# Random-feature linear attention followed by a top-two routed mixture of experts

A Trainium2 kernel in raw Bass, and a series of changes to it. Each change is traced through the code, then its result is given.

Eight batches of 512 rows pass through `body`, in 16 units each, on PE, ACT, DVE and Pool. PE forms the angles in a ring of three `ang` slots, DVE rounds them, ACT takes the sines, and DVE and Pool share the squares by `POOL_SQ`; PE then builds the key-value product and the attention output in the two `misc` PSUM banks. In the same units the previous batch is normalized, its top two experts are chosen, the rows are ranked per expert, and Pool scatters them into `routed_dram` with indirect DMAs. After the bodies, `tile_steps` runs 71 expert tiles while the last batch's routing is finished. Engines are ordered by counting semaphores, whose thresholds are constants or of the form `per * b + off`.

## The inputs

The reference program's inputs, by name, type and shape:

~~~text
L0_attn_x: float32 [8, 512, 128]
L0_attn_proj_mat: float32 [8, 128]
L0_attn_Wq: float32 [128, 128]
L0_attn_bq: float32 [128]
L0_attn_Wk: float32 [128, 128]
L0_attn_bk: float32 [128]
L0_attn_Wv: float32 [128, 128]
L0_attn_bv: float32 [128]
L0_attn_Wo: float32 [128, 128]
L0_attn_bo: float32 [128]
L0_ffn_W1: float32 [8, 128, 512]
L0_ffn_b1: float32 [8, 512]
L0_ffn_W2: float32 [8, 512, 128]
L0_ffn_b2: float32 [8, 128]
L0_ffn_Wr: float32 [128, 8]
L0_ffn_br: float32 [8]
~~~

## The kernel

This version passes the check below. Parts that the changes do not touch are left out, as marked.

~~~python
import math
from contextlib import ExitStack
import concourse.bass as bass
from concourse import mybir
F32 = mybir.dt.float32
U32 = mybir.dt.uint32
BF16 = mybir.dt.bfloat16
F32R = mybir.dt.float32r
F16 = mybir.dt.float16
ALU = mybir.AluOpType
ACT = mybir.ActivationFunctionType
AX = mybir.AxisListType
P = 128
BATCH, LEN = 8, 512
LT = LEN // P
TILES = BATCH * LT
HEADS, DH = 16, 8
HG = 4
G = HEADS // HG
PADH = P // G
FEAT = 128
PARTS = 2
SPL = PARTS * PARTS
BO_PARTS = 3
PADW = PADH + DH
STK = SPL * G * DH
EXP, HID, HT = 8, 512, 4
UC = 1024
UNITS = 2 * HG * G * LEN // UC
HALF = UNITS // 2
RING = 3
KV_STEP = [4, 5, 6, 7, 8, 9, 10, 11]
KV_LAST = [5, 5, 6, 7, 8, 9, 10, 11]
N_WLOADS = 12
N_SETUP = 4
BO_STEPS = 10
POOL_SQ = (1, 3, 4, 6, 8, 10, 12)
TURN = 1.0 / (2.0 * math.pi * math.sqrt(DH))
MAGIC = 12582912.0
TWO_PI = 6.2831850051879883
EPS = 1e-5
KV_SCALE = 1.0 / FEAT
MAGIC_LAST = 0.5 - 1.0 / 256
TOPK = 2
ROWS = BATCH * LEN
REGION = ROWS + P
XW = P + 3
N_TILES = 72
RUN = 71
UNROLL = 8
RING_X = UNROLL
QUAD = UNROLL // 2
AHEAD = 2
SEND_LAG = 3
AT_W1, AT_B2, AT_B1 = HID, 2 * HID, 2 * HID + P
WROW = AT_B1 + HT
W_RING = 4
NOW = WROW - AT_W1
EARLY_TILES = 40
EARLY_BATCHES = 6
BIAS_E = EXP // 2
ADDS_ON_DVE = (0, 1, 2, 3, 5, 15, 16, 24, 25, 26, 27, 28, 29, 30, 31, 32)
SENDS_AT = 24
READS_AT = 4
SUMS_ON_PE = (4, 6, 7)
LAST_CUT = 3
def slot(phase, u):
    return (UNITS * phase + u) % RING
def before(u, pool):
    return sum((x in POOL_SQ) == pool for x in range(u))
def build(nc, x, proj, Wq, bq, Wk, bk, Wv, bv, Wo, bo, W1, b1, W2, b2, Wr, br,
          c_ident, c_negi, c_mask, c_iota, c_base, c_tile, c_tri, c_tok, c_pad, out):
    parts_dram = nc.dram_tensor("parts_dram", [BATCH, 2, PARTS, P, LEN], F32).ap()
    routed_dram = nc.dram_tensor("routed_dram", [(EXP + 1) * REGION, XW], F32).ap()
    expert_dram = nc.dram_tensor("expert_dram", [TOPK * ROWS + N_TILES * P, P], F32).ap()
# ... lines 76 to 78 left out
    with ctx:
        def sb(name, shape, dt=F32):
            return ctx.enter_context(nc.sbuf_tensor(name, shape, dt))
        def sem(name):
            return ctx.enter_context(nc.semaphore(name))
# ... lines 84 to 155 left out
        def take(n):
            free_at[0] += n
            return fflat[:, free_at[0] - n:free_at[0]]
# ... lines 159 to 174 left out
        def cut(n):
            table_at[0] += n
            return tflat[:, table_at[0] - n:table_at[0]]
# ... lines 178 to 190 left out
        ang = ctx.enter_context(nc.psum_tensor("ang", [P, 3, UC], F32))
        misc = ctx.enter_context(nc.psum_tensor("misc", [P, 2, 512], F32))
# ... lines 193 to 218 left out
        def wait(eng, name, per, b, off):
            sm = s[name] if isinstance(name, str) else name
            if isinstance(b, int):
                if per * b + off > 0:
                    eng.wait_ge(sm, per * b + off)
            else:
                eng.wait_ge(sm, b * per + off)
        def hold(eng, name, per, b, off):
            wait(eng, name, per, b, off)
            if not isinstance(b, int):
                eng.sem_inc(s["held"], 1)
# ... lines 230 to 235 left out
        def back(i, r, n):
            return (i, r - n) if r >= n else (i - 1, r - n + UNROLL)
        def dense(pads):
            return pads.rearrange("p n (a w) -> p n a w", a=HG)[:, :, :, 0:DH]
        tile8 = [P, LT, EXP]
        def sum_parts(n):
            return (slice(0, LAST_CUT), slice(LAST_CUT, LT)) if n == BATCH - 1 else (slice(0, LT),)
        def sum_at(n, part):
            bank = banks[SUMS_ON_PE.index(n) + (part.start > 0)]
            return bank[:, part.start * P:part.stop * P]
# ... lines 246 to 250 left out
        def over(v, shape):
            return v.broadcast_to(shape)
        def tile_steps(steps):
            for n in range(RUN + SEND_LAG):
                steps(n, *divmod(n, UNROLL))
        def entries(engine, table, i, most):
            cols = table[0:1, i * UNROLL:(i + 1) * UNROLL] if isinstance(i, int) \
                else table[0:1, bass.ds(i * UNROLL, UNROLL)]
            return nc.values_load_multi_w_load_instructions(cols, engines=[engine], min_val=0, max_val=most)[1]
        def entry(engine, n):
            return nc.values_load_multi_w_load_instructions(tab_e[0:1, n:n + 1], engines=[engine], min_val=0,
                                                            max_val=EXP - 1)[1][0]
        def expert(x_e):
            return experts[:, bass.ds(x_e, 1), :].rearrange("p a n -> p (a n)")
        def sequences(body):
            for b in range(BATCH):
                body(b, b % RING)
        def split(eng, b, side):
            wait(eng, "kq"[side] + "_ev", 1, b, 1)
            eng.tensor_tensor(parts[:, side, 1, :], qk_f[:, side, :], parts[:, side, 0, :].bitcast(F32), ALU.subtract)\
                .then_inc(s["split"], 1)
        def x_of(b):
            return x_all[:, b * LT:(b + 1) * LT, :]
        @block.sync
        def _(sp):
# ... lines 276 to 286 left out
            def write(b, side):
# ... lines 288 to 290 left out
                hold(sp, "parts_out", 32, b, 16 * side + 16)
            def read(b, side, hg):
                hold(sp, "angles", UNITS, b, HALF * side + 2 * hg + 2 - UNITS)
                rows = parts_dram[b, side].rearrange("i (d h) n -> (i d) (h n)", d=DH)
                src = rows[:, hg * G * LEN:(hg + 1) * G * LEN].rearrange("r (g n) -> r g n", g=G)
                half = PARTS * DH * G
                for j in range(PARTS):
                    sp.dma_start(stk[j * half:(j + 1) * half, side, hg, :].bitcast(F32), src).then_inc(stk_in[side][hg], 16)
            def at_unit(b, u):
                hold(sp, "angles", UNITS, b, u + 1)
            def load_x(b):
                sp.dma_start(x_of(b), x_rows[b]).then_inc(x_rows_in[b], 16)
# ... lines 303 to 386 left out
        def _(pe):
# ... lines 388 to 390 left out
            pe.transpose(raw_bank[0][:, P:P + 2], bqk_p[:, :], ident[0:2, 0:2]).then_inc(s["raw_T"], 1)
            def x_T(b, *free):
                pe.wait_ge(x_rows_in[b], 16)
                if free:
                    wait(pe, *free)
                for t in range(LT):
                    mm = pe.transpose(misc[:, 0, t * P:(t + 1) * P], x_of(b)[:, t, :], ident[:, :])
                mm.then_inc(s["xT_mm"], 1)
            def project(side, bank, b, *free):
                wait(pe, "xT_ev", 1, b, 1)
                wait(pe, *free)
                pe.matmul(misc[:, bank, :], wT[:, side, :], xT[:, :], start=True, stop=True)\
                    .then_inc(s["kq"[side] + "_mm"], 1)
            def v_product(b, bank, *free):
                wait(pe, *free)
                for t in range(LT):
                    mm = pe.matmul(misc[:, bank, t * P:(t + 1) * P], xT[:, t * P:(t + 1) * P], wT[:, 2, :],
                                   start=True, stop=True)
                mm.then_inc(s["v_mm"], 1)
# ... lines 410 to 424 left out
            def first_heads(i):
                if i == 0:
                    pe.wait_ge(s["sel_ok"], 1)
                    pe.wait_ge(s["raw_ev"], 2)
                    pe.wait_ge(s["k_ev"], 1)
                else:
                    pe.wait_ge(s["split"], 1)
                mm = pe.matmul(sel_out, sel[:, i, :], parts[:, 0, i, :], start=(i == 0), stop=(i == PARTS - 1))
                if i == PARTS - 1:
                    mm.then_inc(s["sel_mm"], 1)
            def angles(b, ph, u):
# ... lines 436 to 440 left out
                elif half == 0:
                    wait(pe, stk_in[side][hg], 16 * PARTS, b, 16 * PARTS)
                wait(pe, "sines", UNITS, b, u - RING + 1)
                a = ang[:, slot(ph, u), :]
# ... lines 445 to 462 left out
            def squared(b, u):
                wait(pe, "sq_v", UNITS - len(POOL_SQ), b, before(u + 1, False))
                wait(pe, "sq_p", len(POOL_SQ), b, before(u + 1, True))
            def kv_product(b, u, *free):
                hg, half = u // 2, u % 2
                squared(b, u)
                if u == 0:
                    wait(pe, "v_ev", 1, b, 1)
                    wait(pe, *free)
                for t in range(2):
                    for g in range(G):
                        at = (t * G + g) * FEAT
                        mm = pe.matmul(misc[32 * g:32 * g + 32, 0, 0:2 * FEAT].rearrange("p (a m) -> p a m", a=2),
                                       v_pad[:, 2 * half + t, g, hg * PADH:(hg + 1) * PADH],
                                       feats[:, u, :, at:at + FEAT],
                                       start=(u == 0 and t == 0), stop=(u == HALF - 1 and t == 1),
                                       skip_group_check=True)
                mm.then_inc(s["kvT_mm"], 1)
            def v_total(b, *free):
                wait(pe, *free)
                pe.matmul(misc[:, 1, P:P + 2], wT[:, 2, :], x_sum[:, b % 2, :], start=True, stop=True,
                          skip_group_check=True).then_inc(s["v_sum_mm"], 1)
            def kv_turn(b):
                wait(pe, "kvT_ev", 1, b, 1)
                for a in range(2):
                    mm = pe.transpose(misc[:, 0, a * P:(a + 1) * P], kvT[:, a, :], ident[:, :])
                mm.then_inc(s["kv_mm"], 1)
            def out_product(b, hg, a, *free):
                u = HALF + 2 * hg
                if a == 0:
                    wait(pe, "sines", UNITS, b, u + 2)
                else:
                    squared(b, u + 1)
                if hg == 0 and a == 0:
                    wait(pe, "kv_ev", 1, b, 1)
                    wait(pe, *free)
                for g in range(G):
                    mm = pe.matmul(misc[32 * g:32 * g + 32, 1, :], kv_pad[:, a, g, hg * PADH:(hg + 1) * PADH],
                                   feats[:, 2 * hg + g // 2, a, (g % 2) * LEN:(g % 2 + 1) * LEN],
                                   start=(hg == 0 and a == 0), stop=(hg == HG - 1 and a == 1),
                                   skip_group_check=True)
                if a == 1:
                    mm.then_inc(s["out_mm"], 1)
            def wo_product(b):
                wait(pe, "out_ev", 1, b, 1)
                pe.wait_ge(s["bo_ok"], BO_STEPS)
                pe.matmul(misc[:, 1, :].rearrange("p (t d) -> p t d", t=LT), ones_3[:, :],
                          bo_3[:, :].unsqueeze(1).broadcast_to([2 * PADH + 1, LT, P]),
# ... lines 511 to 514 left out
                mm.then_inc(s["wo_mm"], 1)
            def rows_T(b, *free):
                wait(pe, "xn_ok", 1, b, 1)
                wait(pe, *free)
                for t in range(LT):
                    mm = pe.transpose(misc[:, 1, t * P:(t + 1) * P], rows_s[:, t, 0:P], ident[:, :])
                mm.then_inc(s["xr_mm"], 1)
            def logits(b, *free):
                wait(pe, "xr_ev", 1, b, 1)
                wait(pe, *free)
                for t in range(LT):
                    mm = pe.matmul(misc[:, 1, t * EXP:(t + 1) * EXP], xr_T[:, t * P:(t + 1) * P], wr_s[:, :],
                                   start=True, stop=True)
                mm.then_inc(s["lg_mm"], 1)
            def ranks(b, *free):
                wait(pe, "picked", 1, b, 1)
                wait(pe, *free)
                o = misc[:, 1, :]
                n = LT * EXP
                pe.matmul(o[:, 0:n], tri[:, :], picks[:, :], start=True, stop=False, skip_group_check=True)
                for t in range(1, LT):
                    pe.matmul(o[:, t * EXP:n], ones_b[:, :], picks[:, 0:n - t * EXP],
                              start=False, stop=False, skip_group_check=True)
                for t in range(LT):
                    mm = pe.matmul(o[:, n:n + EXP], ones_b[:, :], picks[:, t * EXP:(t + 1) * EXP],
                                   start=False, stop=(t == LT - 1), skip_group_check=True)
                mm.then_inc(s["rk_mm"], 1)
            def bias_partial(h, *free):
                pe.wait_ge(s["w2_in"], 16 * EXP)
                pe.wait_ge(s["b1_ok"], 1)
                wait(pe, *free)
                for x_e in range(h * BIAS_E, (h + 1) * BIAS_E):
                    at = (x_e % BIAS_E) * P
# ... lines 548 to 552 left out
                mm.then_inc(s["bp_mm"], 1)
            def bias_final(h, *free):
                pe.wait_ge(s["bp_ev"], h + 1)
                wait(pe, *free)
                pe.matmul(misc[:, 1, :], part_32[:, :].broadcast_to([P, P]), bias_part[h], start=True, stop=True)\
                    .then_inc(s["b2_mm"], 1)
            def body(b, ph):
                first = isinstance(b, int) and b == 0
                last = isinstance(b, int) and b == BATCH - 1
                for u in range(UNITS):
                    angles(b, ph, u)
                    if not (first and u == 0):
                        reduce_turns(b, ph, u - 1)
                    if u == 0 and not first:
                        out_product(b - 1, 2, 0)
                    if last and u == 0:
                        bias_partial(0, "v_ev", 1, b, 1)
                    if u == 1 and not last:
                        x_T(b + 1, *(("q_ev", 1, b, 1) if first else ("v_ev", 1, b, 1)))
                    if first and u == 3:
                        wo_turn()
                    if u == 1 and not first:
                        out_product(b - 1, 2, 1)
                    if u == 2 and not first:
                        out_product(b - 1, 3, 0)
                    if u == 3 and not first:
                        out_product(b - 1, 3, 1)
                    if last and u in (6, 7):
                        bias_final(u - 6, *(("y_ok", 1, b, 0) if u == 6 else ("b2_ok", 1, 0, 1)))
                    if last and u == 2:
                        bias_partial(1, "bp_ev", 1, 0, 1)
                    for step in (k for k, at in enumerate(KV_LAST if last else KV_STEP) if at == u):
                        kv_product(b, step, *(("raw_ev", 1, b, 3) if first else ("bp_ev", 1, 0, 2) if last
                                                             else ("xT_ev", 1, b, 2)))
                    if u == 4 and not first:
                        wo_product(b - 1)
                    if u == 6 and not last:
                        project(0, 1, b + 1, *(("v_ev", 1, b, 1) if first else ("y_ok", 1, b, 0)))
                    if u == 7 and not last:
                        project(1, 1, b + 1, "k_ev", 1, b, 2)
                    if u == 8 and not first:
                        rows_T(b - 1, *(("b2_ok", 1, 0, 2) if last else ("q_ev", 1, b, 2)))
                    if u == 9:
                        v_total(b, *(("q_ev", 1, b, 2) if first else ("xr_ev", 1, b, 0)))
                        if not first:
                            logits(b - 1, "xr_ev", 1, b, 0)
                    if u == 12:
                        kv_turn(b)
                        if not first:
                            ranks(b - 1, "lg_ok", 1, b, 0)
                    if u == 13:
                        out_product(b, 0, 0, *(("q_ev", 1, b, 2) if first else ("based", 1, b, 0)))
                        out_product(b, 0, 1)
                    if u == 14:
                        out_product(b, 1, 0)
                    if u == 15:
                        out_product(b, 1, 1)
                        if not last:
                            v_product(b + 1, 0, "kv_ev", 1, b, 1)
            first_heads(0)
            v_product(0, 1, "k_ev", 0, 0, 1)
            first_heads(1)
            pe.wait_ge(s["setup"], N_SETUP)
            sequences(body)
            e = BATCH
            def x_turn(i, r):
                wait(pe, x_in_sem[r % RING_X], 16, i, 16 * (r // RING_X) + 16)
                wait(pe, "xT_e", UNROLL, i, r - 1)
                if i == 0 and r < 2:
                    pe.wait_ge(s["sines"], UNITS * BATCH - 1)
                pe.transpose(xT_bank[r % 2][:, 0:P], xg[:, r % RING_X, 0:P], ident[:, :]).then_inc(s["xT_t"], 1)
# ... lines 624 to 633 left out
            def second_layer(i, r, x_e):
                wait(pe, "h_e", UNROLL, i, r + 1)
                wait(pe, "y_e", UNROLL, i, r - 1)
                for j in range(HT):
                    mm = pe.matmul(y_bank[r % 2][:, 0:P], hidT[:, r % 2, j * P:(j + 1) * P],
                                   expert(x_e)[:, j * P:(j + 1) * P],
                                   start=(j == 0), stop=(j == HT - 1))
                mm.then_inc(s["y_t"], 1)
            def steps(n, i, r):
                if n < RUN:
                    first_layer(i, r)
                if n == 0:
                    wo_product(e - 1)
                if n == 9:
                    rows_T(e - 1, "y_ok", 1, e, 0)
                if n == 11:
                    logits(e - 1, "xr_ev", 1, e, 0)
                if n == 18:
                    ranks(e - 1, "lg_ok", 1, e, 0)
                if 1 <= n <= RUN:
                    second_layer(*back(i, r, 1), of_tile[n - 1])
                if n + 2 < RUN:
                    x_turn(i, r + 2)
                if n + 1 < RUN:
                    if n + 1 == EARLY_TILES:
                        pe.wait_ge(s["tab_ok"], 4)
                    of_tile.append(entry(mybir.EngineType.PE, n + 1))
            pe.wait_ge(s["tab_ok"], 2)
            of_tile = [entry(mybir.EngineType.PE, 0)]
            reduce_turns(e, e % RING, -1)
            out_product(e - 1, 2, 0)
            out_product(e - 1, 2, 1)
            x_turn(0, 0)
            x_turn(0, 1)
            out_product(e - 1, 3, 0)
            out_product(e - 1, 3, 1)
            tile_steps(steps)
            pe.wait_ge(s["xT_e"], RUN)
# ... lines 672 to 681 left out
        def _(act):
            def out_evac(b):
# ... lines 684 to 686 left out
                act.activation(outT[:, :], misc[:, 1, :], ACT.Identity, bias=c_sum[:, :]).then_inc(s["out_ev"], 1)
            def proj_evac(b, side, bank):
                wait(act, "kq"[side] + "_mm", 1, b, 1)
                wait(act, "split", 2, b, side - 1)
# ... lines 691 to 705 left out
            def rows_evac(b):
                wait(act, "xr_mm", 1, b, 1)
                act.activation(xr_T[:, :], misc[:, 1, :], ACT.Copy).then_inc(s["xr_ev"], 1)
            of_tile = []
            def bias_evac(h):
                act.wait_ge(s["bp_mm"], h + 1)
                act.wait_ge(s["v_mm"], BATCH)
                act.activation(bias_part[h], misc[:, 0, :], ACT.Copy).then_inc(s["bp_ev"], 1)
# ... lines 714 to 738 left out
            def body(b, ph):
                first = isinstance(b, int) and b == 0
                last = isinstance(b, int) and b == BATCH - 1
                for u in range(UNITS):
                    if last and u in (1, 3):
                        bias_evac(u // 2)
                    if last and u == 14:
                        act.wait_ge(s["tab_ok"], 2)
                        of_tile.append(entry(mybir.EngineType.Activation, 0))
                    if u == 3 and not first:
                        out_evac(b - 1)
                    if u in (6, 7) and not last:
                        proj_evac(b + 1, u - 6, 1)
                    if u == 8 and not first:
                        rows_evac(b - 1)
                    sines(b, ph, u)
# ... lines 755 to 760 left out
            def weights(i, r, x_e):
                wait(act, "y_e", UNROLL, i, r + 1 - W_RING)
                act.activation(w_now[:, r % W_RING, :],
                               expert(x_e)[:, AT_W1:WROW], ACT.Copy).then_inc(s["w_ok"], 1)
# ... lines 765 to 801 left out
        def _(dve):
# ... lines 803 to 808 left out
            def x_evac(b):
# ... lines 810 to 812 left out
                dve.tensor_scalar(xT[:, :], misc[:, 0, :], 1.0, 0.0, ALU.mult, ALU.add,
                                  accum_out=x_sum[:, b % 2, 0:1]).then_inc(s["xT_ev"], 1)
            def permuted(w, bank, col):
                dve.tensor_copy(wT[:, w, :].rearrange("p (d h) -> p d h", d=DH),
                                bank[:, col:col + P].rearrange("p (h d) -> p d h", d=DH))
# ... lines 818 to 838 left out
            def chain(ins):
                n_set[0] += 1
                ins.then_inc(s["setup"], 1)
                dve.wait_ge(s["setup"], n_set[0])
# ... lines 843 to 864 left out
            def round_turns(b, ph, u):
                wait(dve, "angles", UNITS, b, u + 1)
                wait(dve, "reduced", UNITS, b, u - 1)
                dve.tensor_scalar(turns[:, u % 2, :], ang[:, slot(ph, u), :], MAGIC, -MAGIC, ALU.add, ALU.add)\
                    .then_inc(s["rounded"], 1)
            def square(b, u):
                if u % UNITS in POOL_SQ:
                    return
                wait(dve, "sines", UNITS, b, u + 1)
                f = feats[:, u % HALF, 1, :]
                dve.tensor_tensor(f, f, f, ALU.mult).then_inc(s["sq_v"], 1)
            def v_total_evac(b):
                wait(dve, "v_sum_mm", 1, b, 1)
                dve.wait_ge(s["bv_ok"], 1)
                dve.tensor_scalar(v_sum[:, :], misc[:, 1, P:P + 1], -2.0 * KV_SCALE, bv_col[:, :],
                                  ALU.mult, ALU.add).then_inc(s["v_sum_ok"], 1)
            def kvT_evac(b):
                wait(dve, "kvT_mm", HALF, b, HALF)
                wait(dve, "v_sum_ok", 1, b, 1)
                dve.tensor_scalar(kvT[:, 1, :], misc[:, 0, FEAT:2 * FEAT], 4.0, v_sum[:, :], ALU.mult, ALU.add)
                dve.tensor_copy(kvT[:, 0, :], misc[:, 0, 0:FEAT]).then_inc(s["kvT_ev"], 1)
            def kv_evac(b):
                wait(dve, "kv_mm", 1, b, 1)
                wait(dve, "out_mm", HG, b, 0)
                dve.tensor_copy(dense(kv_pad[:, :, :, :].rearrange("p a g w -> p (a g) w")),
                                misc[:, 0, 0:2 * P].rearrange("p (g a d) -> p g a d", a=HG, d=DH))\
                    .then_inc(s["kv_ev"], 1)
            def c_evac(b):
                wait(dve, "kvT_ev", 1, b, 1)
                dve.tensor_reduce(c_raw[:, :], kvT[:, 1, :], AX.X, ALU.add).then_inc(s["c_raw_ok"], 1)
                wait(dve, "c_raw_ok", 1, b, 1)
                wait(dve, "out_ev", 1, b, 0)
                dve.tensor_scalar(c_sum[:, :], c_raw[:, :], -0.5, None, ALU.mult).then_inc(s["c_ev"], 1)
            def v_evac(b, bank):
                wait(dve, "v_mm", 1, b, 1)
                dve.scalar_tensor_tensor(out=dense(v_pad[:, :, :, :].rearrange("p t g w -> p (t g) w")),
                                         in0=misc[:, bank, :].rearrange("p (g a d) -> p g a d", a=HG, d=DH),
                                         scalar=KV_SCALE,
                                         in1=bv_bc[:, :, :].rearrange("p t (g a d) -> p (t g) a d", a=HG, d=DH),
                                         op0=ALU.mult, op1=ALU.add).then_inc(s["v_ev"], 1)
            def statistics(b):
                wait(dve, "y_ok", 1, b, 1)
                for t in range(LT):
                    ins = dve.bn_stats(stats[:, t, :], y[:, t, :])
                ins.then_inc(s["ln_stat"], 1)
            def moments(b):
                hold(dve, "ln_stat", 1, b, 1)
                for t in range(LT):
                    ins = dve.bn_aggr(mv[:, t, :], stats[:, t, :])
                ins.then_inc(s["ln_aggr"], 1)
            def take_logits(b):
                wait(dve, "lg_mm", 1, b, 1)
                dve.tensor_tensor(lg[:, :, :], misc[:, 1, 0:LT * EXP].rearrange("p (t e) -> p t e", e=EXP),
                                  over(br_bc[:, :].unsqueeze(1), tile8), ALU.add).then_inc(s["lg_ok"], 1)
            def largest(b):
                hold(dve, "lg_ok", 1, b, 1)
                for t in range(LT):
                    ins = dve.max(top8[:, t, :], lg[:, t, :])
                ins.then_inc(s["top_ok"], 1)
            def which(b):
                hold(dve, "top_ok", 1, b, 1)
                for t in range(LT):
                    ins = dve.max_index(idx8[:, t, :], top8[:, t, :], lg[:, t, :])
                ins.then_inc(s["idx_ok"], 1)
            n_picks = LT * EXP
            def take_ranks(b):
                wait(dve, "rk_mm", 1, b, 1)
                wait(dve, "based", 1, b, 0)
                dve.tensor_tensor(slot_m[:, :, :], misc[:, 1, 0:n_picks].rearrange("p (t e) -> p t e", e=EXP),
                                  over(base[:, :].unsqueeze(1), tile8), ALU.add).then_inc(s["slot_ok"], 1)
            def move_base(b):
                wait(dve, "slot_ok", 1, b, 1)
                dve.tensor_tensor(base[:, :], misc[:, 1, n_picks:n_picks + EXP], base[:, :], ALU.add)\
                    .then_inc(s["based"], 1)
            def slot_numbers(b):
                wait(dve, "slotk_ok", 1, b, 1)
                with nc.allow_low_precision(reason="one whole number among zeros, kept exactly"):
                    dve.tensor_reduce(slots[:, :, :], slot_k[:, :, :, :], AX.X, ALU.add).then_inc(s["slots_ok"], 1)
            def residual(b):
                wait(dve, "wo_mm", 1, b, 1)
                dve.wait_ge(x_rows_in[b], 16)
                dve.wait_ge(s["wload"], 16 * N_WLOADS)
                dve.tensor_tensor(y[:, :, :], misc[:, 1, :].rearrange("p (t d) -> p t d", t=LT), x_of(b), ALU.add)\
                    .then_inc(s["y_ok"], 1)
            def wo_evac():
                dve.wait_ge(s["raw_T"], 3)
                b1_T = misc[:, 0, P:P + EXP * HT]
                dve.tensor_copy(b1_s[:, :], b1_T)
                dve.tensor_scalar(experts[:, :, AT_B1:WROW], b1_T.rearrange("p (e j) -> p e j", e=EXP), -1.0, None,
                                  ALU.mult).then_inc(s["b1_ok"], 1)
                dve.tensor_copy(woT[:, :], misc[:, 0, 0:P]).then_inc(s["raw_ev"], 1)
# ... lines 956 to 962 left out
            def rchain(ins):
                n_rt[0] += 1
                ins.then_inc(s["rt"], 1)
                dve.wait_ge(s["rt"], n_rt[0])
# ... lines 967 to 971 left out
            def add_shifted(dst, prev, d):
                dve.tensor_copy(dst[:, 0:d], prev[:, 0:d])
                rchain(dve.tensor_tensor(dst[:, d:EXP], prev[:, d:EXP], prev[:, 0:EXP - d], ALU.add))
# ... lines 975 to 978 left out
            def late_counts():
                dve.wait_ge(s["tab_ok"], 2)
                dve.wait_ge(s["based"], BATCH)
                dve.tensor_copy(ends_u[:, :], base[:, :]).then_inc(s["pads_at"], 1)
                counted(MAGIC_LAST)
            def late_gains():
# ... lines 985 to 987 left out
            def late_sums():
                add_shifted(cum_a, full, 1)
                add_shifted(cum_b, cum_a, 2)
            def late_sum_4():
                add_shifted(cum_a, cum_b, 4)
            late = (slice(None), slice(0, late_n))
            late_cube = [P, late_n, EXP]
            def late_ends():
                ended_by(late_n, cum_a)
            def late_experts():
                rchain(dve.tensor_reduce(e_f[late], ended[late], AX.X, ALU.add))
            def late_steps():
                rchain(dve.tensor_tensor(ended[late], ended[late], over(gain.unsqueeze(1), late_cube), ALU.mult))
            def late_starts():
                rchain(dve.tensor_reduce(start_f[late], ended[late], AX.X, ALU.add))
            def late_rows():
                rchain(dve.tensor_scalar(first_at, used, float(P), None, ALU.mult))
                rchain(dve.tensor_tensor(start_f[late], tile_no[late], start_f[late], ALU.subtract))
                rchain(dve.tensor_scalar(start_f[late], start_f[late], float(P), first_at[:, 0:1], ALU.mult, ALU.add))
            def late_table():
                e_l, s_l, r_l, in_use = e_f[late], start_f[late], row_f[late], ended[:, 0:late_n, 0]
                rchain(dve.tensor_scalar(in_use, e_l, float(EXP), None, ALU.is_lt))
                rchain(dve.tensor_tensor(s_l, s_l, in_use, ALU.mult))
                rchain(dve.scalar_tensor_tensor(out=r_l, in0=e_l, scalar=float(REGION), in1=s_l,
                                                op0=ALU.mult, op1=ALU.add))
                rchain(dve.tensor_scalar(e_w[:, EARLY_TILES:N_TILES], e_l, float(EXP - 1), None, ALU.min))
                dve.tensor_copy(tab_row[:, EARLY_TILES:N_TILES], r_l).then_inc(s["tab_ok"], 1)
                dve.tensor_copy(tab_e[:, EARLY_TILES:N_TILES], e_w[:, EARLY_TILES:N_TILES]).then_inc(s["tab_ok"], 1)
            LAST_ROUND = ((7, bias_add), (8, bias_add))
            BEFORE_ROUND = ((6, moments), (10, take_logits), (13, move_base))
            AFTER_ROUND = ((5, residual), (10, largest))
            AFTER_SQUARE = ((5, statistics), (10, which), (12, take_ranks), (13, slot_numbers))
            def body(b, ph):
                first = isinstance(b, int) and b == 0
                last = isinstance(b, int) and b == BATCH - 1
                for u in range(UNITS):
                    for step, piece in (() if first else BEFORE_ROUND):
                        if u == step:
                            piece(b - 1)
                    for step, piece in (LAST_ROUND if last else ()):
                        if u == step:
                            piece(u - LAST_ROUND[0][0])
                    if u == 10:
                        v_total_evac(b)
                    round_turns(b, ph, u)
                    if u == 11:
                        kvT_evac(b)
                    for step, piece in (() if first else AFTER_ROUND):
                        if u == step:
                            piece(b - 1)
                    if u == 14:
                        c_evac(b)
                    if not (first and u < 2):
                        square(b, u - 2)
                    for step, piece in (() if first else AFTER_SQUARE):
                        if u == step:
                            piece(b - 1)
                    if u == 1 and not last:
                        x_evac(b + 1)
                    if first and u == 1:
                        late_setup()
                        dve.wait_ge(s["v_zero"], 2)
                        dve.wait_ge(s["consts"], 2 + LT)
                        v_evac(0, 1)
                    if first and u == 3:
                        wo_evac()
                    if u == 12:
                        kv_evac(b)
                    if u == 15 and not last:
                        v_evac(b + 1, 0)
            sequences(body)
            e = BATCH
            square(e, -2)
            square(e, -1)
            LAST_PIECES = ((1, residual), (2, statistics), (3, moments), (12, take_logits), (13, largest), (14, which),
                           (19, take_ranks), (20, move_base), (22, slot_numbers))
            LATE_TABLE = ((21, late_counts), (23, late_gains), (24, late_sums), (25, late_sum_4), (25, late_ends),
                          (27, late_experts), (28, late_steps), (29, late_starts), (31, late_rows), (32, late_table))
            def x_evac_tile(i, r):
                wait(dve, "xT_t", UNROLL, i, r + 1)
# ... lines 1068 to 1107 left out
            def add_input(i, r):
                wait(dve, x_in_sem[r % RING_X], 16, i, 16)
                wait(dve, "w_ok", UNROLL, i, r + 1)
                wait(dve, "y_e", UNROLL, i, r + 1 - W_RING)
                dve.tensor_tensor(xb[:, r % W_RING, :], xg[:, r % RING_X, 0:P], w_now[:, r % W_RING, HID:HID + P],
                                  ALU.add).then_inc(s["xb_v"], 1)
# ... lines 1114 to 1138 left out
            for n in range(BATCH):
                if n in SUMS_ON_PE:
                    dve.wait_ge(s["sum_mm"], SUMS_ON_PE.index(n) + 1)
                else:
                    dve.wait_ge(y_in_sem[n], 32)
                    dve.tensor_tensor(y_back[:, n, 0, :, :], y_back[:, n, 0, :, :], y_back[:, n, 1, :, :], ALU.add)\
                        .then_inc(s["sum2"], 1)
                    dve.wait_ge(s["sum2"], sum(m not in SUMS_ON_PE for m in range(n + 1)))
                for t in range(LT):
                    ins = dve.bn_stats(stats_f[:, n, t, :], summed_rows(n, t))
# ... lines 1149 to 1161 left out
        def _(pool):
            pool.memset(v_pad[:, :, :, :], 0.0).then_inc(s["v_zero"], 1)
            pool.memset(kv_pad[:, :, :, :], 0.0).then_inc(s["v_zero"], 1)
            def square(b, u):
                if u % UNITS not in POOL_SQ:
                    return
                wait(pool, "sines", UNITS, b, u + 1)
                f = feats[:, u % HALF, 1, :]
                pool.tensor_tensor(f, f, f, ALU.mult).then_inc(s["sq_p"], 1)
            def rsqrt(per, n, base):
                wait(pool, "ln_aggr", per, n, base + 1)
                pool.tensor_tensor(rstd[:, :], mv[:, :, 1], eps_t[:, :], ALU.add).then_inc(s["ln_eps"], 1)
                wait(pool, "ln_eps", per, n, base + 1)
                pool.tensor_tensor(shift[:, :], zero_t[:, :], mv[:, :, 0], ALU.subtract)
                pool.tensor_tensor(rstd[:, :], rstd[:, :], half_t[:, :], ALU.pow).then_inc(s["ln_pow"], 1)
                wait(pool, "ln_pow", per, n, base + 1)
                pool.tensor_tensor(shift[:, :], shift[:, :], rstd[:, :], ALU.mult).then_inc(s["ln_shift"], 1)
            def deviation(b):
# ... lines 1180 to 1214 left out
            def early_counts():
                pool.wait_ge(s["split"], 2 * BATCH)
                pool.wait_ge(s["based"], EARLY_BATCHES)
                chain(pool.tensor_tensor(cnt, base[:, :], base_0[:, :], ALU.subtract))
                chain(pool.tensor_scalar(cnt, cnt, 1.0 / P, -MAGIC_LAST, ALU.mult, ALU.add))
# ... lines 1220 to 1255 left out
            EARLY_TABLE = ((3, early_counts), (5, early_sums), (7, early_ends), (8, early_starts), (12, early_table))
            def body(b, ph):
                first = isinstance(b, int) and b == 0
                last = isinstance(b, int) and b == BATCH - 1
                for u in range(UNITS):
                    if not (first and u < 2):
                        square(b, u - 2)
                    if u == 6 and not first:
                        deviation(b - 1)
                        normalize(b - 1)
                    for step, piece in (EARLY_TABLE if last else ()):
                        if u == step:
                            piece()
                    if u in (7, 9) and not last:
                        split(pool, b + 1, (u - 7) // 2)
                    if first and u == 4:
                        bo_parts()
                    if u == 11 and not first:
                        chosen(b - 1)
                    if u == 13 and not first:
                        slots_of_picks(b - 1)
                    if u in (14, 15) and not first:
                        send_rows(b - 1, u - 14)
            def chosen(b):
                hold(pool, "idx_ok", 1, b, 1)
                pool.tensor_copy(pick_no[:, :, :], idx8[:, :, 0:TOPK]).then_inc(s["no_ok"], 1)
                wait(pool, "no_ok", 1, b, 1)
                for k in range(TOPK):
                    ins = pool.tensor_tensor(hot[:, k, :, :], over(iota[:, :].unsqueeze(1), tile8),
                                             over(pick_no[:, :, k:k + 1], tile8), ALU.subtract)
                ins.then_inc(s["off_ok"], 1)
                hold(pool, "off_ok", 1, b, 1)
                pool.tensor_scalar(hot[:, :, :, :], hot[:, :, :, :], 0.0, None, ALU.is_equal).then_inc(s["hot_ok"], 1)
                wait(pool, "hot_ok", 1, b, 1)
                pool.tensor_tensor(picks[:, :], hot[:, 0, :, :].rearrange("p t e -> p (t e)"),
                                   hot[:, 1, :, :].rearrange("p t e -> p (t e)"), ALU.add).then_inc(s["picked"], 1)
                pool.tensor_tensor(rows_s[:, :, P + 2:XW], top8[:, :, 0:1], top8[:, :, 1:2], ALU.subtract)
                pool.tensor_copy(rows_s[:, :, P:P + 1], pick_no[:, :, 0:1])
                pool.tensor_scalar(rows_s[:, :, P + 1:P + 2], rows_s[:, :, P + 1:P + 2], float(LEN), None, ALU.add)\
                    .then_inc(s["meta"], 1)
            def slots_of_picks(b):
                wait(pool, "slot_ok", 1, b, 1)
                for k in range(TOPK):
                    ins = pool.tensor_tensor(slot_k[:, k, :, :], hot[:, k, :, :], slot_m[:, :, :], ALU.mult)
                ins.then_inc(s["slotk_ok"], 1)
            def send_rows(b, k, tiles=range(LT)):
                hold(pool, "slots_ok", 1, b, 1)
                hold(pool, "meta", 1, b, 1)
                for t in tiles:
                    pool.indirect_dma_start(routed_dram, bass.IndirectOffsetOnAxis(slots[:, k, t:t + 1], 0),
                                            rows_s[:, t, :], None).then_inc(s["scattered"], 16)
            sequences(body)
            square(BATCH, -2)
            square(BATCH, -1)
            def add_input(i, r):
                wait(pool, x_in_sem[r % RING_X], 16, i, 16)
                wait(pool, "w_ok", UNROLL, i, r + 1)
                wait(pool, "y_e", UNROLL, i, r + 1 - W_RING)
                pool.tensor_tensor(xb[:, r % W_RING, :], xg[:, r % RING_X, 0:P], w_now[:, r % W_RING, HID:HID + P],
                                   ALU.add).then_inc(s["xb_p"], 1)
            def steps(n, i, r):
                if n == 5:
                    rsqrt(1, BATCH - 1, 0)
                if n == 16:
                    chosen(BATCH - 1)
                if n == 21:
                    slots_of_picks(BATCH - 1)
                if SENDS_AT <= n < SENDS_AT + TOPK * LT:
                    send_rows(BATCH - 1, (n - SENDS_AT) // LT, ((n - SENDS_AT) % LT,))
                if n < RUN and n not in ADDS_ON_DVE:
                    add_input(i, r)
                if n >= SEND_LAG:
# ... lines 1328 to 1344 left out
_INS = ["attn_x", "attn_proj_mat", "attn_Wq", "attn_bq", "attn_Wk", "attn_bk", "attn_Wv", "attn_bv", "attn_Wo",
# ... lines 1346 to 1360 left out
def kernel(**inputs):
# ... lines 1362 to 1369 left out
    for name, a in every:
        arrays[name] = a
        args.append(nc.dram_tensor(name, a.shape, _mybir.dt.from_np(a.dtype), kind="ExternalInput").ap())
    args.append(nc.dram_tensor("out", (BATCH, LEN, P), F32, kind="ExternalOutput").ap())
# ... lines 1374 to 1377 left out
~~~

## The check

Each version is built for the chip and then run in the instruction-level simulator with its race detector on. The run must end, and the outputs must be finite and agree with the reference within bounds. A version can fail by a data race (a PSUM bank conflict among them), a semaphore race, a deadlock, NaN or inf, wrong values, a read of memory that it has not written, or a refusal by the build. The simulator fills memory that was never written with NaN and refuses most reads of bytes that still belong to an earlier tile.

## Change 1, to the kernel above

~~~diff
--- before.py
+++ after.py
@@ -34,7 +34,7 @@
 N_WLOADS = 12
 N_SETUP = 4
 BO_STEPS = 10
-POOL_SQ = (1, 3, 4, 6, 8, 10, 12)
+POOL_SQ = (1, 3, 4, 6, 8, 10, 12, 14)
 TURN = 1.0 / (2.0 * math.pi * math.sqrt(DH))
 MAGIC = 12582912.0
 TWO_PI = 6.2831850051879883
@@ -1014,9 +1014,9 @@
                 dve.tensor_copy(tab_row[:, EARLY_TILES:N_TILES], r_l).then_inc(s["tab_ok"], 1)
                 dve.tensor_copy(tab_e[:, EARLY_TILES:N_TILES], e_w[:, EARLY_TILES:N_TILES]).then_inc(s["tab_ok"], 1)
             LAST_ROUND = ((7, bias_add), (8, bias_add))
-            BEFORE_ROUND = ((6, moments), (10, take_logits), (13, move_base))
-            AFTER_ROUND = ((5, residual), (10, largest))
-            AFTER_SQUARE = ((5, statistics), (10, which), (12, take_ranks), (13, slot_numbers))
+            BEFORE_ROUND = ((6, moments), (10, take_logits))
+            AFTER_ROUND = ((5, residual), (10, largest), (12, take_ranks), (12, move_base))
+            AFTER_SQUARE = ((5, statistics), (10, which), (13, slot_numbers))
             def body(b, ph):
                 first = isinstance(b, int) and b == 0
                 last = isinstance(b, int) and b == BATCH - 1
@@ -1032,6 +1032,8 @@
                     round_turns(b, ph, u)
                     if u == 11:
                         kvT_evac(b)
+                    if u == 12:
+                        kv_evac(b)
                     for step, piece in (() if first else AFTER_ROUND):
                         if u == step:
                             piece(b - 1)
@@ -1051,8 +1053,6 @@
                         v_evac(0, 1)
                     if first and u == 3:
                         wo_evac()
-                    if u == 12:
-                        kv_evac(b)
                     if u == 15 and not last:
                         v_evac(b + 1, 0)
             sequences(body)
@@ -1275,7 +1275,9 @@
                     if u == 13 and not first:
                         slots_of_picks(b - 1)
                     if u in (14, 15) and not first:
-                        send_rows(b - 1, u - 14)
+                        send_rows(b - 1, 0, range(2 * (u - 14), 2 * (u - 13)))
+                    if u in (0, 1) and b > 1:
+                        send_rows(b - 2, 1, range(2 * u, 2 * u + 2))
             def chosen(b):
                 hold(pool, "idx_ok", 1, b, 1)
                 pool.tensor_copy(pick_no[:, :, :], idx8[:, :, 0:TOPK]).then_inc(s["no_ok"], 1)
@@ -1307,6 +1309,7 @@
             sequences(body)
             square(BATCH, -2)
             square(BATCH, -1)
+            send_rows(BATCH - 2, 1)
             def add_input(i, r):
                 wait(pool, x_in_sem[r % RING_X], 16, i, 16)
                 wait(pool, "w_ok", UNROLL, i, r + 1)
~~~

Unit 14's square goes to Pool, `kv_evac`, `take_ranks` and `move_base` run right after round 12, and second-pick sends move into the next body or past the last. Two things are to be checked: whether `rows_s` and `slots` keep a batch's values until its deferred sends have read them, and whether the `kv_mm` and `rk_mm` waits after round 12 can be met in PE's order.

Pool sends pick 0 of batch b - 1 in units 14 and 15 of body b, and pick 1 in units 0 and 1 of the next body. Pool returns to `rows_s` from unit 6 on (`normalize`, then `chosen` at 11); in the bodies `slots` is written only by `slot_numbers` at step 13, behind `slotk_ok` from Pool's unit 13. By unit 6 of body b, Pool has issued 8 * (b - 1) sends for batches 0 to b - 2, exactly as in the kernel above. Whatever wait on `scattered` the left-out lines place there therefore stands for the same DMAs. The call after the bodies completes batch 6 at 896, before Pool's first tile step.

At unit 12 PE runs `kv_turn(b)`, then `ranks(b - 1, ...)`. They need `kvT_ev` from DVE step 11, `lg_ok` from step 10, and `picked`, which follows `idx_ok` from step 10. The last `kv_product` needs squares through unit 7 only. None of this needs what DVE issues after round 12, so `kv_mm` and `rk_mm` arrive.

The square counts follow `POOL_SQ` through `before` and `len(POOL_SQ)`: eight on each engine, with unit 14 counted once.

Verdict: it passes the check.

Result: the version passed the check.

## Change 2, to the kernel above

~~~diff
--- before.py
+++ after.py
@@ -1014,9 +1014,9 @@
                 dve.tensor_copy(tab_row[:, EARLY_TILES:N_TILES], r_l).then_inc(s["tab_ok"], 1)
                 dve.tensor_copy(tab_e[:, EARLY_TILES:N_TILES], e_w[:, EARLY_TILES:N_TILES]).then_inc(s["tab_ok"], 1)
             LAST_ROUND = ((7, bias_add), (8, bias_add))
-            BEFORE_ROUND = ((6, moments), (10, take_logits), (13, move_base))
-            AFTER_ROUND = ((5, residual), (10, largest))
-            AFTER_SQUARE = ((5, statistics), (10, which), (12, take_ranks), (13, slot_numbers))
+            BEFORE_ROUND = ((6, moments), (10, take_logits))
+            AFTER_ROUND = ((5, residual), (10, largest), (12, take_ranks), (12, move_base))
+            AFTER_SQUARE = ((5, statistics), (10, which), (13, slot_numbers))
             def body(b, ph):
                 first = isinstance(b, int) and b == 0
                 last = isinstance(b, int) and b == BATCH - 1
~~~

`take_ranks` moves ahead of the square in unit 12, and `move_base` moves from before round 13 to directly after `take_ranks`, both now ahead of `kv_evac`. Two things are to be checked: whether PE reaches `rk_mm` without needing anything the vector engine issues later, and whether `slot_m` and `base` are overwritten only after their earlier readers have finished.

DVE at step 12 now runs `round_turns`, `take_ranks(b - 1)`, `move_base(b - 1)`, then `kv_evac(b)`. On PE, `ranks(b - 1, ...)` in unit 12 follows `angles`, which needs sines through unit 9, and `kv_turn`, which needs `kvT_ev` from DVE step 11. Its own waits are `lg_ok`, from step 10, and `picked`, which Pool gives after `idx_ok`, also from step 10. `kv_ev` is first awaited in unit 13. Nothing that `rk_mm` needs comes from behind `take_ranks` on DVE.

`slot_m` is read by Pool's `slots_of_picks`; DVE's `slot_numbers` of the preceding batch waited for `slotk_ok`, so that read is over. `take_ranks` reads `base`, and `move_base` waits for its `slot_ok`. Pool's `early_counts` reads `base` at unit 3 of the last body; `chosen(6)` stands behind it at unit 11, each Pool core works in order, and `picked` leads through `rk_mm` to this `move_base`.

Bank 1 stays whole too, because `out_product(b, 0, 0)` waits for `based` at b, after both reads.

Verdict: it passes the check.

Result: the version passed the check.

## Change 3, on top of change 1

~~~diff
--- before.py
+++ after.py
@@ -1039,8 +1039,10 @@
                             piece(b - 1)
                     if u == 14:
                         c_evac(b)
-                    if not (first and u < 2):
+                    if not (first and u < 2) and u != 11:
                         square(b, u - 2)
+                    if u == 12:
+                        square(b, 9)
                     for step, piece in (() if first else AFTER_SQUARE):
                         if u == step:
                             piece(b - 1)
~~~

The vector engine's square of unit 9 moves from step 11 to step 12, after `kv_evac`, `take_ranks` and `move_base`. Two things are to be checked: whether each `sq_v` count that `squared` awaits still stands for the same finished squares of `feats`, and whether PE can signal `kv_mm` and `rk_mm` before unit 9 is squared.

With 14 in `POOL_SQ`, DVE squares units 0, 2, 5, 7, 9, 11, 13 and 15, eight per batch. Step 11 now skips its call; step 12 calls `square(b, 10)`, which returns since 10 is Pool's, then `square(b, 9)`. Unit 11 follows at step 13, so the order of the `sq_v` increments is unchanged. `squared(b, 9)` asks for `before(10, False)` = 5, still units 0, 2, 5, 7 and 9. The square works in place on `feats[:, 1, 1, :]`, and `out_product(b, 0, 1)`, which reads it, waits for that count.

DVE waits for `kv_mm` and `rk_mm` before this square. PE's last `kv_product` before `kv_turn` is step 7, whose `squared(b, 7)` needs units 0 to 7. `angles` for unit 12 needs `sines`, and `kv_turn` needs `kvT_ev` from step 11. `ranks` needs `lg_ok` and `picked`, both resting on step 10. None of these counts square 9; its first wait is in unit 13, after both signals. DVE therefore gets through `kv_evac`, `take_ranks` and `move_base`, and then squares unit 9.

Verdict: it passes the check.

Result: the version passed the check.

## Change 4, to the kernel above

~~~diff
--- before.py
+++ after.py
@@ -52,6 +52,7 @@
 QUAD = UNROLL // 2
 AHEAD = 2
 SEND_LAG = 3
+AT_RANKS = 2 * FEAT + EXP
 AT_W1, AT_B2, AT_B1 = HID, 2 * HID, 2 * HID + P
 WROW = AT_B1 + HT
 W_RING = 4
@@ -495,7 +496,6 @@
                     squared(b, u + 1)
                 if hg == 0 and a == 0:
                     wait(pe, "kv_ev", 1, b, 1)
-                    wait(pe, *free)
                 for g in range(G):
                     mm = pe.matmul(misc[32 * g:32 * g + 32, 1, :], kv_pad[:, a, g, hg * PADH:(hg + 1) * PADH],
                                    feats[:, 2 * hg + g // 2, a, (g % 2) * LEN:(g % 2 + 1) * LEN],
@@ -526,10 +526,10 @@
                     mm = pe.matmul(misc[:, 1, t * EXP:(t + 1) * EXP], xr_T[:, t * P:(t + 1) * P], wr_s[:, :],
                                    start=True, stop=True)
                 mm.then_inc(s["lg_mm"], 1)
-            def ranks(b, *free):
+            def ranks(b, bank, *free):
                 wait(pe, "picked", 1, b, 1)
                 wait(pe, *free)
-                o = misc[:, 1, :]
+                o = misc[:, bank, AT_RANKS:]
                 n = LT * EXP
                 pe.matmul(o[:, 0:n], tri[:, :], picks[:, :], start=True, stop=False, skip_group_check=True)
                 for t in range(1, LT):
@@ -599,16 +599,16 @@
                     if u == 12:
                         kv_turn(b)
                         if not first:
-                            ranks(b - 1, "lg_ok", 1, b, 0)
+                            ranks(b - 1, 0, "kvT_ev", 1, b, 1)
                     if u == 13:
-                        out_product(b, 0, 0, *(("q_ev", 1, b, 2) if first else ("based", 1, b, 0)))
+                        out_product(b, 0, 0)
                         out_product(b, 0, 1)
                     if u == 14:
                         out_product(b, 1, 0)
                     if u == 15:
                         out_product(b, 1, 1)
                         if not last:
-                            v_product(b + 1, 0, "kv_ev", 1, b, 1)
+                            v_product(b + 1, 0, *(("kv_ev", 1, b, 1) if first else ("based", 1, b, 0)))
             first_heads(0)
             v_product(0, 1, "k_ev", 0, 0, 1)
             first_heads(1)
@@ -649,7 +649,7 @@
                 if n == 11:
                     logits(e - 1, "xr_ev", 1, e, 0)
                 if n == 18:
-                    ranks(e - 1, "lg_ok", 1, e, 0)
+                    ranks(e - 1, 1, "lg_ok", 1, e, 0)
                 if 1 <= n <= RUN:
                     second_layer(*back(i, r, 1), of_tile[n - 1])
                 if n + 2 < RUN:
@@ -927,14 +927,16 @@
                     ins = dve.max_index(idx8[:, t, :], top8[:, t, :], lg[:, t, :])
                 ins.then_inc(s["idx_ok"], 1)
             n_picks = LT * EXP
+            def ranks_of(b):
+                return misc[:, int(b == BATCH - 1), AT_RANKS:]
             def take_ranks(b):
                 wait(dve, "rk_mm", 1, b, 1)
                 wait(dve, "based", 1, b, 0)
-                dve.tensor_tensor(slot_m[:, :, :], misc[:, 1, 0:n_picks].rearrange("p (t e) -> p t e", e=EXP),
+                dve.tensor_tensor(slot_m[:, :, :], ranks_of(b)[:, 0:n_picks].rearrange("p (t e) -> p t e", e=EXP),
                                   over(base[:, :].unsqueeze(1), tile8), ALU.add).then_inc(s["slot_ok"], 1)
             def move_base(b):
                 wait(dve, "slot_ok", 1, b, 1)
-                dve.tensor_tensor(base[:, :], misc[:, 1, n_picks:n_picks + EXP], base[:, :], ALU.add)\
+                dve.tensor_tensor(base[:, :], ranks_of(b)[:, n_picks:n_picks + EXP], base[:, :], ALU.add)\
                     .then_inc(s["based"], 1)
             def slot_numbers(b):
                 wait(dve, "slotk_ok", 1, b, 1)
~~~

In the bodies `ranks` moves to `misc` bank 0 from column `AT_RANKS`, the tail's stays in bank 1 at that offset, and the `out_product` and `v_product` waits change. Two things are to be checked: whether bank 1's earlier readers finish before `out_product` writes without its `free` waits, and whether bank 0 keeps both `kv_turn`'s columns and the ranks until they are read.

Before unit 13, bank 1 is last read on DVE by `v_total_evac` and `take_logits` at step 10. `kvT_evac` waits for `v_sum_ok`, and `largest` waits for `lg_ok`, before DVE reaches `kv_evac`. ACT's reads are closed on PE itself in unit 9: `v_total` waits for `xr_ev` at b, or in batch 0 for `q_ev` at 2. The ranks that DVE reads in a body now lie in bank 0. So `kv_ev` at b + 1, the wait that stays in `out_product`, follows every bank 1 read of the earlier units.

In bank 0 `kv_turn` fills columns 0 to 255; `ranks` fills 264 to 303, as `AT_RANKS` is 264 and 32 + 8 columns follow. Its `start=True` clears written-bits across the bank but no data, and the key-value accumulation has ended. `take_ranks` waits for `rk_mm` and stands ahead of `kv_evac` on DVE, so neither read meets a PE write. `v_product` overwrites the bank after `based` at b, which `move_base` raises at step 13, behind `kv_evac`; body 0 has no ranks and uses `kv_ev`.

`ranks_of` picks bank 1 for batch 7 alone, as the tail's `ranks` does.

Verdict: it passes the check.

Result: the version passed the check.

## Change 5, on top of change 4

~~~diff
--- before.py
+++ after.py
@@ -488,7 +488,7 @@
                 for a in range(2):
                     mm = pe.transpose(misc[:, 0, a * P:(a + 1) * P], kvT[:, a, :], ident[:, :])
                 mm.then_inc(s["kv_mm"], 1)
-            def out_product(b, hg, a, *free):
+            def out_product(b, hg, a):
                 u = HALF + 2 * hg
                 if a == 0:
                     wait(pe, "sines", UNITS, b, u + 2)
@@ -1032,6 +1032,8 @@
                     if u == 10:
                         v_total_evac(b)
                     round_turns(b, ph, u)
+                    if u == 12:
+                        kv_evac(b)
                     if u == 11:
                         kvT_evac(b)
                     for step, piece in (() if first else AFTER_ROUND):
@@ -1053,8 +1055,6 @@
                         v_evac(0, 1)
                     if first and u == 3:
                         wo_evac()
-                    if u == 12:
-                        kv_evac(b)
                     if u == 15 and not last:
                         v_evac(b + 1, 0)
             sequences(body)
~~~

`kv_evac` moves from the end of unit 12 to directly after `round_turns`, ahead of `take_ranks`, and `out_product` loses its unused `*free` parameter. Two things are to be checked: whether `kv_evac`'s read of `misc` bank 0 is kept apart from PE's `ranks` writes to that bank, and whether every bank 1 reader is done before `out_product` passes `kv_ev`.

At unit 12 PE issues `kv_turn(b)` into bank 0, columns 0 to 255, then, from body 1 on, `ranks(b - 1, 0, "kvT_ev", 1, b, 1)` into columns 264 to 303 of the same bank. `ranks` waits for `kvT_ev`, from DVE step 11, and `picked`, which rests on step 10; neither follows `kv_evac`. `kv_evac` waits for `kv_mm`, raised by the last transpose, and for `out_mm` at 4 * b, reached in unit 3.

In the version it starts from, `take_ranks` and its `rk_mm` wait stood ahead of this copy on DVE. Now nothing does: in body 1, once `kv_mm` is raised, DVE may read bank 0 while PE writes the ranks into it. The columns differ, but the Trainium skill, page "PSUM — Partial Sum Buffer", states that a PE write and a DVE read in one bank and quadrant collide whatever their bytes. This is an unordered conflict, and a chip could be harmed by it.

Bank 1 holds: `v_total_evac` and `take_logits` end behind `v_sum_ok` and `lg_ok` before `kv_evac`, and PE's unit 9 waits cover ACT's reads.

Verdict: it fails with a data race.

Result: the version failed with a data race.

~~~text
PsumBankConflict: PSUM bank conflict (core 0): DVE READ(misc) and the earlier PE WRITE(misc) both use PSUM bank 6, partitions 0-31, and nothing orders them: the earlier instruction is PE instruction #335 and engine DVE is only synchronized with PE instructions through #327. Two engines may not access one 2048-byte PSUM bank within the same 32-partition quadrant at the same time, reads included and whether or not their bytes overlap (here partitions 0-127 on PE and 0-127 on DVE): the bank is one single-ported RAM per partition and the hardware does not arbitrate. On trn2 the NEFF runs to completion and NRT reports TRAINIUM_NC_ERROR_TYPE_PSUM_COLLISION (NRT_EXEC_COMPLETED_WITH_ERR, code 1004), a colliding read can return corrupted data and a colliding Activation or DVE write is mostly dropped; measured for every pairing of a PE write, an Activation read or write and a DVE read or write in one block, clean across quadrants and across banks. Order the two with a semaphore wait, or put them on different banks. (neuron-cc's scheduler fences such pairs, in a pass concourse does not run; Tile serializes the accesses to each PSUM bank.)
[cut]
~~~
